# Cross-attention with layer norms, then top-2 routed mixture of SwiGLU experts

A Trainium2 kernel in raw Bass, and a series of changes to it. Each change is traced through the code, then its result is given.

The first stage, `attend_and_route`, loops over four batches with `Fori`, and inside each pass walks two units of four 128-row tiles in the order of `SCHEDULE`. The tensor engine transposes and multiplies into the PSUM buffers `ring`, `simp` and `rout`, the scalar engine evacuates `ring` and takes exponentials, VectorE does statistics, scaling and routing, and Pool computes reciprocal square roots and scatters routing records into `table`. The second stage, `experts`, loops over `SLOTS` slots of up to three row blocks each: Pool gathers rows, the tensor engine multiplies split weights into `p1`, `p3` and `acc`, and Pool adds the scaled result to the output by indirect DMA. Inside the loops the order between engines is an explicit semaphore count, mostly written as a multiple of the loop variable plus a step inside the pass. `Chain` numbers the steps that an engine waits for on its own semaphore.

## The inputs

The reference program's inputs, by name, type and shape:

~~~text
x: float32 [4, 1024, 1024]
ctx_512: float32 [4, 1024, 256]
L0_xattn_W_k: float32 [256, 256]
L0_xattn_b_k: float32 [256]
L0_xattn_ln_gamma: float32 [1024]
L0_xattn_ln_beta: float32 [1024]
L0_ffn_gate_w: float32 [1024, 8]
L0_ffn_w1: float32 [8, 1024, 3584]
L0_ffn_w2: float32 [8, 3584, 1024]
L0_ffn_w3: float32 [8, 1024, 3584]
~~~

## The kernel

This version passes the check below. Parts that the changes do not touch are left out, as marked.

~~~python
import concourse.bass as bass
from concourse import mybir
from contextlib import ExitStack
F32 = mybir.dt.float32
F32R = mybir.dt.float32r
I32 = mybir.dt.int32
U32 = mybir.dt.uint32
ALU = mybir.AluOpType
ACT = mybir.ActivationFunctionType
AX = mybir.AxisListType
P = 128
BATCH, SEQ, D = 4, 1024, 1024
CD = 256
E, M = 8, 3584
T = BATCH * SEQ
KT = D // P
MT = M // P
BANK = 512
UNIT = 4
UNITS = SEQ // (UNIT * P)
BT = SEQ // P
LIST = T
NOROW = T
SB = 3
PADROW = E * LIST
TAB = E * LIST + 4 * P
SLOTS = (2 * T // P + E + 2 * E) // SB
META = 32
assert SLOTS < META
LN_EPS, SIM_EPS = 1e-5, 1e-6
SIM_SCALE = 1024 ** -0.5
def wait_apart(eng, sem, value, met):
    value = eng.snap(value) if not isinstance(value, int) else value
    eng.wait_ge(*met)
    eng.wait_ge(sem, value)
class Chain:
    def __init__(self, eng, sem, base, per_pass):
        self.eng, self.sem, self.base, self.n, self.per_pass = eng, sem, base, 0, per_pass
    def __call__(self, ins, met=None):
        self.n += 1
        ins.then_inc(self.sem, 1)
        if met:
            wait_apart(self.eng, self.sem, self.base + self.n, met)
        else:
            self.eng.wait_ge(self.sem, self.base + self.n)
    def close(self):
        assert self.n == self.per_pass, (self.n, self.per_pass)
def attend_and_route(nc, x, ctx_in, W_k, b_k, gamma, beta, gate_w, x1_out, x2_rows, table, meta):
    RING_PRE = 2
    RING_B = 12 + UNITS * 18
    with ExitStack() as st:
        def sb(name, shape, dt=F32):
            return st.enter_context(nc.sbuf_tensor(name, shape, dt))
        def sem(name):
            return st.enter_context(nc.semaphore(name))
        xin = sb("xin", [P, UNITS, UNIT, D])
        ctxt = sb("ctxt", [P, BT, CD])
        wk_in = sb("wk_in", [P, 2, CD])
        wkT = sb("wkT", [P, 2, CD])
        bk_row = sb("bk_row", [1, CD])
        ones_row = sb("ones_row", [1, BANK])
        gam = sb("gam", [P, D])
        bet = sb("bet", [P, D])
# ... lines 64 to 73 left out
        z = sb("z", [P, 2, D])
        x1 = sb("x1", [P, 2, D])
        x2 = sb("x2", [P, 2, D])
        x2T = sb("x2T", [P, 2, KT, P])
        st_a = sb("st_a", [P, UNIT, 2, 6])
        mv_a = sb("mv_a", [P, UNIT, 2])
        rs_a = sb("rs_a", [P, UNIT])
        st_s = sb("st_s", [P, 2, 2, 6])
        mv_s = sb("mv_s", [P, 2, 2])
        rs_s = sb("rs_s", [P, 2])
        st_b = sb("st_b", [P, 2, 2, 6])
        mv_b = sb("mv_b", [P, 2, 2])
        rs_b = sb("rs_b", [P, 2])
        ve = sb("ve", [P, 12])
        mhalf = sb("mhalf", [P, UNIT])
        leps = sb("leps", [P, UNIT])
        seps = sb("seps", [P, 1])
        nmx = sb("nmx", [P, 2])
        esum = sb("esum", [P, 2])
        rsum = sb("rsum", [P, 2])
        lg = sb("lg", [P, BT, E])
        pr = sb("pr", [P, BT, E])
        t0 = sb("t0", [P, BT, E])
        oh1 = sb("oh1", [P, BT, E])
        oh2 = sb("oh2", [P, BT, E])
        both = sb("both", [P, BT, E])
# ... lines 100 to 119 left out
        ring = st.enter_context(nc.psum_tensor("ring", [P, 2, BANK], F32))
        simp = st.enter_context(nc.psum_tensor("simp", [P, 2, D], F32))
        rout = st.enter_context(nc.psum_tensor("rout", [P, BANK], F32))
        lgp = rout[:, 0:BT * E].rearrange("p (t e) -> p t e", e=E)
        rkp = rout[:, BT * E:2 * BT * E].rearrange("p (t e) -> p t e", e=E)
        totp = rout[:, 2 * BT * E:2 * BT * E + E]
        s_const = sem("s_const")
        s_pool = sem("s_pool")
        s_mask = sem("s_mask")
        s_init = sem("s_init")
        s_ctx = sem("s_ctx")
        s_xin = [sem(f"s_xin{i}") for i in range(UNITS)]
        s_ring = sem("s_ring")
        s_ev = sem("s_ev")
# ... lines 134 to 151 left out
        s_rk = sem("s_rk")
        s_rec = sem("s_rec")
        s_scat = sem("s_scat")
        s_dv = sem("s_dv")
        s_pq = sem("s_pq")
        xr = x.rearrange("b (t p) d -> (b t) p d", p=P)
        outr = x1_out.rearrange("b (t p) d -> (b t) p d", p=P)
# ... lines 159 to 161 left out
        def _(sp):
            sp.dma_start(wk_in[:, :, :], W_k.rearrange("(a p) c -> p a c", p=P)).then_inc(s_const, 16)
            sp.dma_start(bk_row[:, :], b_k.rearrange("(a n) -> a n", a=1)).then_inc(s_const, 16)
            sp.dma_start(gam[:, :], gamma.partition_broadcast(P)).then_inc(s_const, 16)
            sp.dma_start(bet[:, :], beta.partition_broadcast(P)).then_inc(s_const, 16)
            sp.dma_start(gw[:, :, :], gate_w.rearrange("(k p) e -> p k e", p=P)).then_inc(s_const, 16)
            with sp.Fori(0, BATCH) as b:
                sp.wait_ge(s_ev, b * RING_B)
                sp.dma_start(ctxt[:, :, :],
                             ctx_in[bass.ds(b, 1)].rearrange("b (t p) c -> p (b t) c", p=P)).then_inc(s_ctx, 16)
                for u in range(UNITS):
                    sp.wait_ge(s_x1, b * BT)
                    sp.dma_start(xin[:, u, :, :], xr[bass.ds(b * BT + u * UNIT, UNIT)].rearrange(
                        "t p d -> p t d")).then_inc(s_xin[u], 16)
                for t in range(BT):
                    sp.wait_ge(s_x1, b * BT + t + 1)
                    sp.dma_start(outr[bass.ds(b * BT + t, 1)].rearrange("t p d -> (t p) d"),
                                 x1[:, t % 2, :]).then_inc(s_st[t % 2], 16)
                    sp.wait_ge(s_x2, b * BT + t + 1)
                    sp.dma_start(x2r[bass.ds(b * BT + t, 1)].rearrange("t p d -> (t p) d"),
                                 x2[:, t % 2, :]).then_inc(s_st[t % 2], 16)
            for i in range(2):
                sp.wait_ge(s_st[i], BATCH * BT // 2 * 32)
        @block.gpsimd
        def _(pool):
            step = Chain(pool, s_pool, 0, 13)
            nc.gpsimd.memset(leps[:, :], LN_EPS).then_inc(s_mask, 1)
            nc.gpsimd.memset(seps[:, :], SIM_EPS / SIM_SCALE ** 2).then_inc(s_mask, 1)
            nc.gpsimd.memset(onesm[:, :], 1.0).then_inc(s_mask, 1)
            nc.gpsimd.memset(zrow[:, :], 0.0).then_inc(s_mask, 1)
            nc.gpsimd.memset(ones_row[:, :], 1.0).then_inc(s_mask, 1)
            nc.gpsimd.memset(mhalf[:, :], -0.5).then_inc(s_mask, 1)
            step(nc.gpsimd.memset(ident[:, :], 1.0))
            step(nc.gpsimd.affine_select(out=ident[:, :], in_=ident[:, :], compare_op=ALU.is_equal, fill=0.0,
                                         base=0, pattern=[[1, P]], channel_multiplier=-1))
            step(nc.gpsimd.memset(before[:, :], 1.0))
            step(nc.gpsimd.affine_select(out=before[:, :], in_=before[:, :], compare_op=ALU.is_gt, fill=0.0,
                                         base=0, pattern=[[1, P]], channel_multiplier=-1))
            step(nc.gpsimd.iota(pref[:, :], [[-1, E]], base=E, channel_multiplier=0))
            step(nc.gpsimd.tensor_copy(preff[:, :], pref[:, :]))
            step(nc.gpsimd.tensor_scalar(eidf[:, :], preff[:, :], -1.0, float(E), ALU.mult, ALU.add))
            step(nc.gpsimd.tensor_scalar(ebase[:, :], eidf[:, :], float(LIST), None, ALU.mult))
            step(nc.gpsimd.tensor_copy(lbase[:, :], ebase[:, :]))
            step(nc.gpsimd.iota(rowid[:, :], [[P, BT]], base=0, channel_multiplier=1))
            step(nc.gpsimd.iota(sidx[:, :, :], [[1, META], [0, E]], base=0, channel_multiplier=0))
            step(nc.gpsimd.iota(empty[:, :, 0:1], [[0, TAB // P], [0, 1]], base=NOROW, channel_multiplier=0))
            step(nc.gpsimd.iota(empty[:, :, 1:2], [[0, TAB // P], [0, 1]], base=0, channel_multiplier=0))
            step.close()
            pool.dma_start(table.rearrange("(p n) c -> p (n c)", p=P),
                           empty[:, :, :].rearrange("p n c -> p (n c)")).then_inc(s_init, 16)
            pool.wait_ge(s_mask, 6)
            pool.dma_start(x2_rows[T:T + 1, :], zrow[:, :]).then_inc(s_init, 16)
            pool.wait_ge(s_init, 32)
            with pool.Fori(0, BATCH) as b:
                step = Chain(pool, s_pq, b * (UNITS * (1 + UNIT * 2)), UNITS * (1 + UNIT * 2))
                def sim_rstd(t):
                    pool.wait_ge(s_mvs, b * BT + t + 1)
                    step(nc.gpsimd.tensor_tensor(ve[:, 4 + t % 2:5 + t % 2], mv_s[:, t % 2, 1:2], seps[:, :],
                                                 ALU.add))
                    nc.gpsimd.tensor_tensor(rs_s[:, t % 2:t % 2 + 1], ve[:, 4 + t % 2:5 + t % 2], mhalf[:, 0:1],
                                            ALU.pow).then_inc(s_rss, 1)
                def row_rstd(t):
                    pool.wait_ge(s_mvb, b * BT + t + 1)
                    step(nc.gpsimd.tensor_tensor(ve[:, 8 + t % 2:9 + t % 2], mv_b[:, t % 2, 1:2], leps[:, 0:1],
                                                 ALU.add))
                    nc.gpsimd.tensor_tensor(rs_b[:, t % 2:t % 2 + 1], ve[:, 8 + t % 2:9 + t % 2], mhalf[:, 0:1],
                                            ALU.pow).then_inc(s_rsb, 1)
                for u in range(UNITS):
                    pool.wait_ge(s_mva, b * UNITS + u + 1)
                    step(nc.gpsimd.tensor_tensor(ve[:, 0:UNIT], mv_a[:, :, 1], leps[:, :], ALU.add))
                    nc.gpsimd.tensor_tensor(rs_a[:, :], ve[:, 0:UNIT], mhalf[:, :], ALU.pow).then_inc(s_rsa, 1)
                    for what, t in SCHEDULE:
                        if what == "stats":
                            sim_rstd(u * UNIT + t)
                        elif what == "x1":
                            row_rstd(u * UNIT + t)
                step.close()
                wait_apart(pool, s_rec, b + 1, (s_init, 32))
                for c in range(2):
                    for t in range(BT):
                        pool.indirect_dma_start(
                            out=table, out_offset=bass.IndirectOffsetOnAxis(ap=posi[:, c, t:t + 1], axis=0),
                            in_=rec[:, c, t, :], in_offset=None).then_inc(s_scat, 16)
            pool.wait_ge(s_scat, BATCH * 2 * BT * 16)
        @block.tensor
        def _(pe):
            pe.wait_ge(s_pool, 2)
            pe.wait_ge(s_mask, 6)
            pe.wait_ge(s_const, 80)
            for dc in range(2):
                for c in range(2):
                    mm = pe.transpose(ring[:, dc, c * P:(c + 1) * P], wk_in[:, dc, c * P:(c + 1) * P], ident[:, :])
                mm.then_inc(s_ring, 1)
            with pe.Fori(0, BATCH) as b:
                g0 = b * RING_B + RING_PRE
                n = 0
                pe.wait_ge(s_ctx, 16 * b + 16)
# ... lines 259 to 266 left out
                for dc in range(2):
                    for jh in range(2):
                        pe.wait_ge(s_ev, g0 + max(n - 1, 4))
                        o = ring[:, n % 2, :]
                        for c in range(2):
                            pe.matmul(o, wkT[:, c, dc * P:(dc + 1) * P], ctxT[:, c, jh * BANK:(jh + 1) * BANK],
                                      start=(c == 0), stop=False)
                        pe.matmul(o, bk_row[:, dc * P:(dc + 1) * P], ones_row[:, :], start=False,
# ... lines 275 to 286 left out
                for u in range(UNITS):
# ... lines 288 to 305 left out
                    pe.wait_ge(s_ev, g0 + n)
                    def sim(t):
                        pe.wait_ge(s_z1, b * BT + t - 1 if t >= 2 else b * BT)
                        for h in range(2):
                            for dc in range(2):
                                mm = pe.matmul(simp[:, t % 2, h * BANK:(h + 1) * BANK],
                                               oT[:, dc, (t % UNIT) * P:(t % UNIT + 1) * P],
                                               kvT[:, dc, h * BANK:(h + 1) * BANK], start=(dc == 0), stop=(dc == 1))
                        mm.then_inc(s_sim, 1)
                    sim(u * UNIT)
                    sim(u * UNIT + 1)
                    for t in range(u * UNIT, u * UNIT + UNIT):
                        if t % UNIT + 2 < UNIT:
                            sim(t + 2)
                        pe.wait_ge(s_x2, b * BT + t + 1)
                        for h in range(2):
                            pe.wait_ge(s_ev, g0 + n - 1)
                            for j in range(4):
                                k = 4 * h + j
                                mm = pe.transpose(ring[:, n % 2, j * P:(j + 1) * P],
                                                  x2[:, t % 2, k * P:(k + 1) * P], ident[:, :])
                            mm.then_inc(s_ring, 1)
                            n += 1
                        if t == 0:
                            pe.wait_ge(s_rec, b)
                        pe.wait_ge(s_ev, g0 + n)
                        for k in range(KT):
                            mm = pe.matmul(lgp[:, t, :], x2T[:, t % 2, k, :], gw[:, k, :], start=(k == 0),
                                           stop=(k == KT - 1))
                        mm.then_inc(s_lg, 1)
                assert n == RING_B
                pe.wait_ge(s_both, b + 1)
                for t in range(BT):
                    for q in range(t + 1):
                        pe.matmul(rkp[:, t, :], before[:, :] if q == t else onesm[:, :], both[:, q, :],
                                  start=(q == 0), stop=(q == t))
                for t in range(BT):
                    mm = pe.matmul(totp, onesm[:, :], both[:, t, :], start=(t == 0), stop=(t == BT - 1))
                mm.then_inc(s_rk, 1)
        @block.scalar
        def _(act):
            def put(out, in_):
                nc.scalar.activation(out, in_, ACT.Copy).then_inc(s_ev, 1)
            for dc in range(2):
                act.wait_ge(s_ring, dc + 1)
                put(wkT[:, :, dc * P:(dc + 1) * P], ring[:, dc, 0:2 * P].rearrange("p (c j) -> p c j", c=2))
            with act.Fori(0, BATCH) as b:
                g0 = b * RING_B + RING_PRE
                n = 0
                for c in range(2):
                    for jh in range(2):
                        act.wait_ge(s_ring, g0 + n + 1)
                        put(ctxT[:, c, jh * BANK:(jh + 1) * BANK], ring[:, n % 2, :])
                        n += 1
                for dc in range(2):
                    for jh in range(2):
                        act.wait_ge(s_ring, g0 + n + 1)
                        put(kvT[:, dc, jh * BANK:(jh + 1) * BANK], ring[:, n % 2, :])
                        n += 1
                for q in range(BT // 2):
                    act.wait_ge(s_ring, g0 + n + 1)
                    put(kv[:, 2 * q:2 * q + 2, :], ring[:, n % 2, :].rearrange("p (h c) -> p h c", h=2))
                    n += 1
                for u in range(UNITS):
                    for t in range(UNIT):
                        for h in range(2):
                            act.wait_ge(s_ring, g0 + n + 1)
                            put(pT[:, 4 * h:4 * h + 4, t * P:(t + 1) * P],
                                ring[:, n % 2, :].rearrange("p (k i) -> p k i", k=4))
                            n += 1
                    for dc in range(2):
                        act.wait_ge(s_ring, g0 + n + 1)
                        put(oT[:, dc, :], ring[:, n % 2, :])
                        n += 1
                    for what, t in SCHEDULE:
                        t += u * UNIT
                        if what == "scores":
                            act.wait_ge(s_nmx, b * BT + t + 1)
                            nc.scalar.activation(z[:, t % 2, :], z[:, t % 2, :], ACT.Exp, bias=nmx[:, t % 2:t % 2 + 1],
                                                 accum_out=esum[:, t % 2:t % 2 + 1]).then_inc(s_exp, 1)
                        elif what == "x2":
                            for h in range(2):
                                act.wait_ge(s_ring, g0 + n + 1)
                                put(x2T[:, t % 2, 4 * h:4 * h + 4, :],
                                    ring[:, n % 2, :].rearrange("p (k i) -> p k i", k=4))
                                n += 1
                act.wait_ge(s_lgr, b + 1)
                nc.scalar.activation(pr[:, :, :], lg[:, :, :], ACT.Exp).then_inc(s_pe, 1)
        @block.vector
        def _(dve):
            V = nc.vector
            dve.wait_ge(s_pool, 13)
            dve.wait_ge(s_const, 80)
            with dve.Fori(0, BATCH) as b:
                step = Chain(dve, s_dv, b * DV_STEPS, DV_STEPS)
                def stats(t):
                    dve.wait_ge(s_sim, b * BT + t + 1)
                    V.bn_stats(st_s[:, t % 2, 0, :], simp[:, t % 2, 0:BANK])
                    step(V.bn_stats(st_s[:, t % 2, 1, :], simp[:, t % 2, BANK:D]), met=(s_const, 80))
                    V.bn_aggr(mv_s[:, t % 2, :], st_s[:, t % 2, :, :].rearrange("p a s -> p (a s)")
                              ).then_inc(s_mvs, 1)
                def scores(t):
                    dve.wait_ge(s_mvs, b * BT + t + 1)
                    zt = z[:, t % 2, :]
                    V.scalar_tensor_tensor(out=zt, in0=simp[:, t % 2, :], scalar=mv_s[:, t % 2, 0:1], in1=gam[:, :],
                                           op0=ALU.subtract, op1=ALU.mult).then_inc(s_z1, 1)
                    dve.wait_ge(s_rss, b * BT + t + 1)
                    dve.wait_ge(s_z1, b * BT + t + 1)
                    step(V.scalar_tensor_tensor(out=zt, in0=zt, scalar=rs_s[:, t % 2:t % 2 + 1], in1=bet[:, :],
                                                op0=ALU.mult, op1=ALU.add))
                    V.tensor_reduce(nmx[:, t % 2:t % 2 + 1], zt, AX.X, ALU.max, negate=True).then_inc(s_nmx, 1)
                def x1_tile(u, t):
                    g = u * UNIT + t
                    dve.wait_ge(s_exp, b * BT + g + 1)
                    step(V.reciprocal(rsum[:, g % 2:g % 2 + 1], esum[:, g % 2:g % 2 + 1]))
                    if g >= 2:
                        dve.wait_ge(s_st[g % 2], b * (BT // 2 * 32) + 32 * (g // 2))
                    else:
                        dve.wait_ge(s_st[g % 2], b * (BT // 2 * 32))
                    V.scalar_tensor_tensor(out=x1[:, g % 2, :], in0=z[:, g % 2, :], scalar=rsum[:, g % 2:g % 2 + 1],
                                           in1=xin[:, u, t, :], op0=ALU.mult, op1=ALU.add).then_inc(s_x1, 1)
                    dve.wait_ge(s_x1, b * BT + g + 1)
                    V.bn_stats(st_b[:, g % 2, 0, :], x1[:, g % 2, 0:BANK])
                    step(V.bn_stats(st_b[:, g % 2, 1, :], x1[:, g % 2, BANK:D]), met=(s_const, 80))
                    V.bn_aggr(mv_b[:, g % 2, :], st_b[:, g % 2, :, :].rearrange("p a s -> p (a s)")
                              ).then_inc(s_mvb, 1)
                def x2_tile(g):
                    dve.wait_ge(s_mvb, b * BT + g + 1)
                    dve.wait_ge(s_rsb, b * BT + g + 1)
                    dve.wait_ge(s_lg, b * BT + max(g - 1, 0))
                    V.tensor_scalar(x2[:, g % 2, :], x1[:, g % 2, :], mv_b[:, g % 2, 0:1], rs_b[:, g % 2:g % 2 + 1],
                                    ALU.subtract, ALU.mult).then_inc(s_x2, 1)
                for u in range(UNITS):
                    dve.wait_ge(s_xin[u], b * 16 + 16)
                    for t in range(UNIT):
                        V.bn_stats(st_a[:, t, 0, :], xin[:, u, t, 0:BANK])
                        last = V.bn_stats(st_a[:, t, 1, :], xin[:, u, t, BANK:D])
                    step(last, met=(s_const, 80))
                    for t in range(UNIT):
                        last = V.bn_aggr(mv_a[:, t, :], st_a[:, t, :, :].rearrange("p a s -> p (a s)"))
                    last.then_inc(s_mva, 1)
                    dve.wait_ge(s_mva, b * UNITS + u + 1)
                    dve.wait_ge(s_rsa, b * UNITS + u + 1)
                    for t in range(UNIT):
                        g = 12 + u * 18 + 2 * t - 4 + RING_PRE
                        if t >= 2:
                            dve.wait_ge(s_ring, b * RING_B + g + 2)
                        elif u == 1:
                            dve.wait_ge(s_ring, b * RING_B + 12 + 8 + RING_PRE)
                        else:
                            dve.wait_ge(s_ring, b * RING_B)
                        V.tensor_scalar(pn[:, t % 2, :], xin[:, u, t, :], mv_a[:, t, 0:1], rs_a[:, t:t + 1],
                                        ALU.subtract, ALU.mult).then_inc(s_pn, 1)
                    for what, t in SCHEDULE:
                        if what == "stats":
                            stats(u * UNIT + t)
                        elif what == "scores":
                            scores(u * UNIT + t)
                        elif what == "x1":
                            x1_tile(u, t)
                        else:
                            x2_tile(u * UNIT + t)
                def wide(a):
                    return a.unsqueeze(2).to_broadcast([P, BT, E])
                def pref_b():
                    return preff[:, :].unsqueeze(1).to_broadcast([P, BT, E])
# ... lines 472 to 474 left out
                dve.wait_ge(s_pe, b + 1)
                step(V.tensor_reduce(msum[:, :], pr[:, :, :], AX.X, ALU.add))
                step(V.reciprocal(m2[:, :], msum[:, :]))
                step(V.tensor_tensor(pr[:, :, :], pr[:, :, :], wide(m2[:, :]), ALU.mult))
                def choose(top, onehot):
                    step(V.tensor_reduce(top, pr[:, :, :], AX.X, ALU.max))
                    step(V.tensor_tensor(t0[:, :, :], pr[:, :, :], wide(top), ALU.is_equal))
                    step(V.tensor_tensor(t0[:, :, :], t0[:, :, :], pref_b(), ALU.mult))
                    step(V.tensor_reduce(mk[:, :], t0[:, :, :], AX.X, ALU.max))
                    step(V.tensor_tensor(onehot, t0[:, :, :], wide(mk[:, :]), ALU.is_equal))
                choose(m1[:, :], oh1[:, :, :])
                step(V.scalar_tensor_tensor(out=pr[:, :, :], in0=oh1[:, :, :], scalar=-2.0, in1=pr[:, :, :],
                                            op0=ALU.mult, op1=ALU.add))
                choose(m2[:, :], oh2[:, :, :])
                V.tensor_tensor(both[:, :, :], oh1[:, :, :], oh2[:, :, :], ALU.add).then_inc(s_both, 1)
                step(V.tensor_tensor(msum[:, :], m1[:, :], m2[:, :], ALU.add))
                step(V.reciprocal(mk[:, :], msum[:, :]))
# ... lines 492 to 501 left out
                step(V.tensor_scalar(rowid[:, :], rowid[:, :], float(SEQ), None, ALU.add))
                V.tensor_copy(posi[:, :, :], posf[:, :, :]).then_inc(s_rec, 1)
                step.close()
            step = Chain(dve, s_dv, BATCH * DV_STEPS, 38)
# ... lines 506 to 527 left out
            def by_slot(a):
                return a[0:1, :].unsqueeze(1).to_broadcast([1, META, E])
# ... lines 530 to 549 left out
            step(V.tensor_scalar(pl, metaf[:, 1, :], float(2 * P - PADROW), None, ALU.add))
            V.tensor_tensor(pl, pl, is3, ALU.mult).then_inc(s_dv, 1)
            dve.wait_ge(s_dv, BATCH * DV_STEPS + 39)
            V.tensor_scalar(metaf[:, 2, :], pl, float(PADROW), None, ALU.add).then_inc(s_dv, 1)
            dve.wait_ge(s_dv, BATCH * DV_STEPS + 40)
            V.tensor_copy(meta[:, :, :], metaf[:, :, :]).then_inc(s_dv, 1)
            step.close()
SCHEDULE = [("stats", 0), ("stats", 1), ("scores", 0), ("scores", 1), ("x1", 0), ("stats", 2), ("x2", 0),
            ("scores", 2), ("x1", 1), ("stats", 3), ("x2", 1), ("scores", 3), ("x1", 2), ("x2", 2), ("x1", 3),
            ("x2", 3)]
DV_STEPS = UNITS * (1 + UNIT * 4) + 1 + 3 + 5 + 1 + 5 + 2 + 2 + 1 + 4 + 2
def experts(nc, w1, w3, w2, out, x2_rows, table, meta):
    STEP4 = MT // 4 - 1
    with ExitStack() as st:
        def sb(name, shape, dt=F32):
            return st.enter_context(nc.sbuf_tensor(name, shape, dt))
        def sem(name):
            return st.enter_context(nc.semaphore(name))
# ... lines 568 to 584 left out
        p1 = st.enter_context(nc.psum_tensor("p1", [P, BANK], F32))
        p3 = st.enter_context(nc.psum_tensor("p3", [P, BANK], F32))
        acc = st.enter_context(nc.psum_tensor("acc", [P, SB, D], F32))
# ... lines 588 to 614 left out
        block = st.enter_context(nc.Block())
        def slot_value(eng, row, s, most):
            return eng.value_load(meta[0:1, row, bass.ds(s, 1)], min_val=0, max_val=most)
        @block.sync
        def _(sp):
            def load(e, pair, parity, s):
                if not (isinstance(pair, int) and pair == 0 and isinstance(s, int)):
                    sp.wait_ge(s_lo13, s * MT + pair * 2 - 2)
                sp.dma_start(raw13[parity][:, 0], w1v[bass.ds(e, 1), :, :, bass.ds(pair * 2 * P, 2 * P)].rearrange(
                    "e p k m -> (e p) k m")).then_inc(s_raw13[parity], 16)
                sp.dma_start(raw13[parity][:, 1], w3v[bass.ds(e, 1), :, :, bass.ds(pair * 2 * P, 2 * P)].rearrange(
                    "e p k m -> (e p) k m")).then_inc(s_raw13[parity], 16)
                if not (isinstance(pair, int) and pair == 0 and isinstance(s, int)):
                    sp.wait_ge(s_lo2, s * MT + pair * 2 - 2)
                sp.dma_start(raw2[parity][:, :, :], w2v[bass.ds(e, 1), :, bass.ds(pair * 2, 2), :].rearrange(
                    "e p m d -> (e p) m d")).then_inc(s_raw2[parity], 16)
            e0 = slot_value(sp, 0, 0, E - 1)
            load(e0, 0, 0, 0)
            with sp.Fori(0, SLOTS) as s:
                nb = slot_value(sp, 3, s, SB)
                with sp.If(nb >= 2):
                    e = slot_value(sp, 0, s, E - 1)
                    with sp.Fori(0, MT // 4 - 1) as i:
                        load(e, i * 2 + 1, 1, s)
                        load(e, i * 2 + 2, 0, s)
                    load(e, MT // 2 - 1, 1, s)
                nxt = slot_value(sp, 3, s + 1, SB)
                with sp.If(nxt >= 2):
                    e = slot_value(sp, 0, s + 1, E - 1)
                    load(e, 0, 0, s + 1)
        @block.scalar
        def _(act):
            def split13(s, fills, par4):
                j, half = par4 // 2, par4 % 2
                act.wait_ge(s_raw13[j], (s * (MT // 4) + fills) * 32)
                nc.scalar.activation(hi13[par4 % 2][:, :, :, :].rearrange("p a k c -> p (a k) c"),
                                     raw13[j][:, :, :, half * P:(half + 1) * P].rearrange("p a k c -> p (a k) c"),
                                     ACT.Copy).then_inc(s_hi13, 1)
            def tile(s, base, q, quad, last):
                g = s * MT + base
                if not last:
                    act.wait_ge(s_h3, g + q)
                    split13(s, quad + (1 if q == 3 else 0), (q + 1) % 4)
                act.wait_ge(s_h1, g + q + 1)
                act.wait_ge(s_hid, g + q)
                nc.scalar.activation(sil[:, :], p1[:, 0:SB * P], ACT.Silu).then_inc(s_sil, 1)
                act.wait_ge(s_raw2[q // 2], (s * (MT // 4) + quad) * 16)
                nc.scalar.activation(hi2[q % 2][:, :], raw2[q // 2][:, q % 2, :], ACT.Copy).then_inc(s_hi2, 1)
                act.wait_ge(s_hid, g + q + 1)
                nc.scalar.activation(hhi[q % 2][:, :], hid[:, :], ACT.Copy).then_inc(s_hhi, 1)
            def rows_split(n):
                for q in range(2 * SB):
                    blk, k = q // 2, 4 * (q % 2)
                    act.wait_ge(s_t, n * (2 * SB) + q + 1)
                    nc.scalar.activation(xhi[:, k:k + 4, blk * P:(blk + 1) * P],
                                         (p1, p3)[q % 2][:, :].rearrange("p (k i) -> p k i", k=4),
                                         ACT.Copy).then_inc(s_thi, 1)
            rows_split(0)
            split13(0, 1, 0)
            with act.Fori(0, SLOTS) as s:
                nb = slot_value(act, 3, s, SB)
                nxt = slot_value(act, 3, s + 1, SB)
                with act.If(nb >= 2):
                    with act.Fori(0, STEP4) as i:
                        for q in range(4):
                            tile(s, i * 4, q, i + 1, False)
                    for q in range(4):
                        tile(s, STEP4 * 4, q, STEP4 + 1, q == 3)
                    rows_split(s + 1)
                with act.If(nxt >= 2):
                    split13(s + 1, 1, 0)
                with act.If(nb >= 2):
                    act.wait_ge(s_ids, s * 32 + 32)
                    act.wait_ge(s_out, s + 1)
                    act.wait_ge(s_sc, s * (SB * 16))
                    for j in range(SB):
                        last = nc.scalar.activation(y[:, j, 0:BANK], acc[:, j, 0:BANK], ACT.Copy,
                                                    scale=id_s[:, j, 1:2].bitcast(F32))
                    last.then_inc(s_ya, 1)
        @block.vector
        def _(dve):
            V = nc.vector
            def split13(s, m, par4):
                j, half = par4 // 2, par4 % 2
                g = s * MT + m
                dve.wait_ge(s_hi13, g + 1)
                V.tensor_tensor(lo13[par4 % 2][:, :, :, :].rearrange("p a k c -> p (a k) c"),
                                raw13[j][:, :, :, half * P:(half + 1) * P].rearrange("p a k c -> p (a k) c"),
                                hi13[par4 % 2][:, :, :, :].rearrange("p a k c -> p (a k) c").bitcast(F32),
                                ALU.subtract).then_inc(s_lo13, 1)
            def tile(s, base, q, last):
                g = s * MT + base
                if not last:
                    split13(s, base + (q + 1), (q + 1) % 4)
                dve.wait_ge(s_h3, g + q + 1)
                dve.wait_ge(s_sil, g + q + 1)
                dve.wait_ge(s_hlo, g + q)
                V.tensor_tensor(hid[:, :], sil[:, :], p3[:, 0:SB * P], ALU.mult).then_inc(s_hid, 1)
                dve.wait_ge(s_hi2, g + q + 1)
                V.tensor_tensor(lo2[q % 2][:, :], raw2[q // 2][:, q % 2, :], hi2[q % 2][:, :].bitcast(F32),
                                ALU.subtract).then_inc(s_lo2, 1)
                dve.wait_ge(s_hhi, g + q + 1)
                V.tensor_tensor(hlo[q % 2][:, :], hid[:, :], hhi[q % 2][:, :].bitcast(F32),
                                ALU.subtract).then_inc(s_hlo, 1)
            def rows_split(n):
                for q in range(2 * SB):
                    blk, k = q // 2, 4 * (q % 2)
                    dve.wait_ge(s_thi, n * (2 * SB) + q + 1)
                    V.tensor_tensor(xlo[:, k:k + 4, blk * P:(blk + 1) * P],
                                    (p1, p3)[q % 2][:, :].rearrange("p (k i) -> p k i", k=4),
                                    xhi[:, k:k + 4, blk * P:(blk + 1) * P].bitcast(F32),
                                    ALU.subtract).then_inc(s_tlo, 1)
            rows_split(0)
            split13(0, 0, 0)
            with dve.Fori(0, SLOTS) as s:
                nb = slot_value(dve, 3, s, SB)
                nxt = slot_value(dve, 3, s + 1, SB)
                with dve.If(nb >= 2):
                    with dve.Fori(0, STEP4) as i:
                        for q in range(4):
                            tile(s, i * 4, q, False)
                    for q in range(4):
                        tile(s, STEP4 * 4, q, q == 3)
                    rows_split(s + 1)
                with dve.If(nxt >= 2):
                    split13(s + 1, 0, 0)
                with dve.If(nb >= 2):
                    dve.wait_ge(s_ids, s * 32 + 32)
                    dve.wait_ge(s_out, s + 1)
                    dve.wait_ge(s_sc, s * (SB * 16))
                    for j in range(SB):
                        last = V.tensor_scalar(y[:, j, BANK:D], acc[:, j, BANK:D], id_s[:, j, 1:2].bitcast(F32), None,
                                               ALU.mult)
                    last.then_inc(s_yd, 1)
        @block.tensor
        def _(pe):
            def hidden(s, m, par, nb, after_rows):
# ... lines 752 to 758 left out
                for a, (bank, done) in enumerate(((p1, s_h1), (p3, s_h3))):
# ... lines 760 to 766 left out
                    mm.then_inc(done, 1)
            def down(s, m, par, nb, first, last, blocks=None):
                g = s * MT + m
                pe.wait_ge(s_hlo, g + 1)
                pe.wait_ge(s_lo2, g + 1)
                for j in blocks if blocks is not None else range(nb):
                    for h in range(2):
                        o = acc[:, j, h * BANK:(h + 1) * BANK]
                        rows, cols = slice(j * P, (j + 1) * P), slice(h * BANK, (h + 1) * BANK)
                        pe.matmul(o, hhi[par][:, rows], hi2[par][:, cols], start=first, stop=False)
                        pe.matmul(o, hhi[par][:, rows], lo2[par][:, cols], start=False, stop=False)
                        mm = pe.matmul(o, hlo[par][:, rows], hi2[par][:, cols], start=False, stop=last)
                return mm
            def turn(n, q, first=False):
                blk, k = q // 2, 4 * (q % 2)
                if q == 0:
                    pe.wait_ge(s_xg, n * (SB * 16) + SB * 16)
                if q >= 2:
                    pe.wait_ge(s_tlo, n * (2 * SB) + q - 1)
                elif not first:
                    pe.wait_ge((s_sil, s_hid)[q], n * MT)
                for j in range(4):
                    mm = pe.transpose((p1, p3)[q % 2][:, j * P:(j + 1) * P], xg[:, blk, (k + j) * P:(k + j + 1) * P],
                                      ident[:, :])
                mm.then_inc(s_t, 1)
            def slot(s, nb):
                hidden(s, 0, 0, nb, True)
                hidden(s, 1, 1, nb, False)
                pe.wait_ge(s_ya, s)
                pe.wait_ge(s_yd, s)
                down(s, 0, 0, nb, True, False)
                with pe.Fori(0, MT // 2 - 1) as i:
# ... lines 799 to 809 left out
                turn(s + 1, 5)
            pe.wait_ge(s_id, 2)
            for h in range(2):
                for c in range(4):
                    pe.transpose(acc[:, SB - 1, h * BANK + c * P:h * BANK + (c + 1) * P], ident[:, :], ident[:, :])
            for q in range(2 * SB):
                turn(0, q, first=True)
            with pe.Fori(0, SLOTS) as s:
# ... lines 818 to 820 left out
                with pe.If(nb == 2):
                    slot(s, 2)
        @block.gpsimd
        def _(pool):
            pool.memset(ident[:, :], 1.0).then_inc(s_id, 1)
            pool.wait_ge(s_id, 1)
            nc.gpsimd.affine_select(out=ident[:, :], in_=ident[:, :], compare_op=ALU.is_equal, fill=0.0,
                                    base=0, pattern=[[1, P]], channel_multiplier=-1).then_inc(s_id, 1)
            def records(s, to, done):
                place = slot_value(pool, 1, s, E * LIST)
                third = slot_value(pool, 2, s, E * LIST)
                pool.dma_start(to[:, 0:2, :], table[bass.ds(place, 2 * P), :].rearrange("(j p) c -> p j c", p=P)
                               ).then_inc(done, 16)
                pool.dma_start(to[:, 2, :], table[bass.ds(third, P), :]).then_inc(done, 16)
            def gather(n):
                records(n, id_g, s_idg)
                wait_apart(pool, s_idg, n * 32 + 32, (s_id, 2))
                for j in range(SB):
                    pool.indirect_dma_start(out=xg[:, j, :], out_offset=None, in_=x2_rows,
                                            in_offset=bass.IndirectOffsetOnAxis(ap=id_g[:, j, 0:1], axis=0)
                                            ).then_inc(s_xg, 16)
            gather(0)
            with pool.Fori(0, SLOTS) as s:
                nb = slot_value(pool, 3, s, SB)
                with pool.If(nb >= 2):
                    pool.wait_ge(s_t, s * (2 * SB) + 2 * SB)
                    pool.wait_ge(s_xg, s * (SB * 16) + SB * 16)
                    gather(s + 1)
                    records(s, id_s, s_ids)
                    pool.wait_ge(s_ids, s * 32 + 32)
                    pool.wait_ge(s_ya, s + 1)
                    wait_apart(pool, s_yd, s + 1, (s_id, 2))
                    for j in range(SB):
                        pool.indirect_dma_start(
                            out=out_rows, out_offset=bass.IndirectOffsetOnAxis(ap=id_s[:, j, 0:1], axis=0),
                            in_=y[:, j, :], in_offset=None, compute_op=ALU.add, bounds_check=T - 1,
                            oob_is_err=False).then_inc(s_sc, 16)
                        wait_apart(pool, s_sc, s * (SB * 16) + (j + 1) * 16, (s_id, 2))
def moe_kernel(nc, x, ctx_in, W_k, b_k, gamma, beta, gate_w, w1, w2, w3, out):
    x2_rows = nc.dram_tensor("x2_rows", [T + 1, D], F32, kind="Internal").ap()
    table = nc.dram_tensor("table", [TAB, 2], I32, kind="Internal").ap()
    with nc.sbuf_tensor("meta", [1, 4, META], I32) as meta:
        attend_and_route(nc, x, ctx_in, W_k, b_k, gamma, beta, gate_w, out, x2_rows, table, meta)
        experts(nc, w1, w3, w2, out, x2_rows, table, meta)
_INS = ['x', 'ctx_512', 'L0_xattn_W_k', 'L0_xattn_b_k', 'L0_xattn_ln_gamma', 'L0_xattn_ln_beta', 'L0_ffn_gate_w',
        'L0_ffn_w1', 'L0_ffn_w2', 'L0_ffn_w3']
def kernel(**inputs):
# ... lines 868 to 872 left out
    for name in _INS:
        a = _np.ascontiguousarray(inputs[name])
        arrays[f"in_{name}"] = a
        args.append(nc.dram_tensor(f"in_{name}", a.shape, mybir.dt.from_np(a.dtype), kind="ExternalInput").ap())
    args.append(nc.dram_tensor("out_x", (BATCH, SEQ, D), F32, kind="ExternalOutput").ap())
# ... lines 878 to 881 left out
~~~

## The check

Each version is built for the chip and then run in the instruction-level simulator with its race detector on. The run must end, and the outputs must be finite and agree with the reference within bounds. A version can fail by a data race (a PSUM bank conflict among them), a semaphore race, a deadlock, NaN or inf, wrong values, a read of memory that it has not written, or a refusal by the build. The simulator fills memory that was never written with NaN and refuses most reads of bytes that still belong to an earlier tile.

## Change 1, to the kernel above

~~~diff
--- before.py
+++ after.py
@@ -29,20 +29,13 @@
 assert SLOTS < META
 LN_EPS, SIM_EPS = 1e-5, 1e-6
 SIM_SCALE = 1024 ** -0.5
-def wait_apart(eng, sem, value, met):
-    value = eng.snap(value) if not isinstance(value, int) else value
-    eng.wait_ge(*met)
-    eng.wait_ge(sem, value)
 class Chain:
     def __init__(self, eng, sem, base, per_pass):
         self.eng, self.sem, self.base, self.n, self.per_pass = eng, sem, base, 0, per_pass
-    def __call__(self, ins, met=None):
+    def __call__(self, ins):
         self.n += 1
         ins.then_inc(self.sem, 1)
-        if met:
-            wait_apart(self.eng, self.sem, self.base + self.n, met)
-        else:
-            self.eng.wait_ge(self.sem, self.base + self.n)
+        self.eng.wait_ge(self.sem, self.base + self.n)
     def close(self):
         assert self.n == self.per_pass, (self.n, self.per_pass)
 def attend_and_route(nc, x, ctx_in, W_k, b_k, gamma, beta, gate_w, x1_out, x2_rows, table, meta):
@@ -236,7 +229,8 @@
                         elif what == "x1":
                             row_rstd(u * UNIT + t)
                 step.close()
-                wait_apart(pool, s_rec, b + 1, (s_init, 32))
+                pool.wait_ge(s_rec, b + 1)
+                pool.wait_ge(s_init, 32)
                 for c in range(2):
                     for t in range(BT):
                         pool.indirect_dma_start(
@@ -394,6 +388,8 @@
         @block.vector
         def _(dve):
             V = nc.vector
+            def loaded():
+                dve.wait_ge(s_const, 80)
             dve.wait_ge(s_pool, 13)
             dve.wait_ge(s_const, 80)
             with dve.Fori(0, BATCH) as b:
@@ -401,7 +397,8 @@
                 def stats(t):
                     dve.wait_ge(s_sim, b * BT + t + 1)
                     V.bn_stats(st_s[:, t % 2, 0, :], simp[:, t % 2, 0:BANK])
-                    step(V.bn_stats(st_s[:, t % 2, 1, :], simp[:, t % 2, BANK:D]), met=(s_const, 80))
+                    step(V.bn_stats(st_s[:, t % 2, 1, :], simp[:, t % 2, BANK:D]))
+                    loaded()
                     V.bn_aggr(mv_s[:, t % 2, :], st_s[:, t % 2, :, :].rearrange("p a s -> p (a s)")
                               ).then_inc(s_mvs, 1)
                 def scores(t):
@@ -426,7 +423,8 @@
                                            in1=xin[:, u, t, :], op0=ALU.mult, op1=ALU.add).then_inc(s_x1, 1)
                     dve.wait_ge(s_x1, b * BT + g + 1)
                     V.bn_stats(st_b[:, g % 2, 0, :], x1[:, g % 2, 0:BANK])
-                    step(V.bn_stats(st_b[:, g % 2, 1, :], x1[:, g % 2, BANK:D]), met=(s_const, 80))
+                    step(V.bn_stats(st_b[:, g % 2, 1, :], x1[:, g % 2, BANK:D]))
+                    loaded()
                     V.bn_aggr(mv_b[:, g % 2, :], st_b[:, g % 2, :, :].rearrange("p a s -> p (a s)")
                               ).then_inc(s_mvb, 1)
                 def x2_tile(g):
@@ -440,7 +438,8 @@
                     for t in range(UNIT):
                         V.bn_stats(st_a[:, t, 0, :], xin[:, u, t, 0:BANK])
                         last = V.bn_stats(st_a[:, t, 1, :], xin[:, u, t, BANK:D])
-                    step(last, met=(s_const, 80))
+                    step(last)
+                    loaded()
                     for t in range(UNIT):
                         last = V.bn_aggr(mv_a[:, t, :], st_a[:, t, :, :].rearrange("p a s -> p (a s)"))
                     last.then_inc(s_mva, 1)
@@ -834,7 +833,8 @@
                 pool.dma_start(to[:, 2, :], table[bass.ds(third, P), :]).then_inc(done, 16)
             def gather(n):
                 records(n, id_g, s_idg)
-                wait_apart(pool, s_idg, n * 32 + 32, (s_id, 2))
+                pool.wait_ge(s_idg, n * 32 + 32)
+                pool.wait_ge(s_id, 2)
                 for j in range(SB):
                     pool.indirect_dma_start(out=xg[:, j, :], out_offset=None, in_=x2_rows,
                                             in_offset=bass.IndirectOffsetOnAxis(ap=id_g[:, j, 0:1], axis=0)
@@ -849,13 +849,14 @@
                     records(s, id_s, s_ids)
                     pool.wait_ge(s_ids, s * 32 + 32)
                     pool.wait_ge(s_ya, s + 1)
-                    wait_apart(pool, s_yd, s + 1, (s_id, 2))
+                    pool.wait_ge(s_yd, s + 1)
                     for j in range(SB):
+                        pool.wait_ge(s_id, 2)
                         pool.indirect_dma_start(
                             out=out_rows, out_offset=bass.IndirectOffsetOnAxis(ap=id_s[:, j, 0:1], axis=0),
                             in_=y[:, j, :], in_offset=None, compute_op=ALU.add, bounds_check=T - 1,
                             oob_is_err=False).then_inc(s_sc, 16)
-                        wait_apart(pool, s_sc, s * (SB * 16) + (j + 1) * 16, (s_id, 2))
+                        pool.wait_ge(s_sc, s * (SB * 16) + (j + 1) * 16)
 def moe_kernel(nc, x, ctx_in, W_k, b_k, gamma, beta, gate_w, w1, w2, w3, out):
     x2_rows = nc.dram_tensor("x2_rows", [T + 1, D], F32, kind="Internal").ap()
     table = nc.dram_tensor("table", [TAB, 2], I32, kind="Internal").ap()
~~~

The change removes `wait_apart` and the `met` argument of `Chain`, and writes the two waits out in turn, the data semaphore now first at most sites, with `loaded()` repeating the `s_const` wait. Two things are to be checked: whether each `bn_aggr` still starts only after the `bn_stats` results it reads are complete, and whether each `indirect_dma_start` still starts only after its index buffer and data are complete.

In `stats` and `x1_tile` the first `V.bn_stats` carries no increment and the second goes through `step`, which adds `then_inc(self.sem, 1)` and waits for `self.base + self.n`, the count of `s_dv` steps up to that one. The unit statistics issue eight `bn_stats` and pass the last to `step`. The Trainium skill's page "VectorE: DVE Perf Modes" states that in the cases it measured a semaphore, or one intervening VectorE op, removed the stale read of an earlier result. The last `bn_stats` has the semaphore, and the wait for its increment covers each earlier `bn_stats` too, since VectorE's queue is strict FIFO, so `bn_aggr` reads finished values. `loaded()` asks for 80, five loads of 16, already awaited at the block's head.

The table scatter stands behind `pool.wait_ge(s_rec, b + 1)`, the same count as before, reached by the `posi` copy of that pass. `records` adds 32 to `s_idg`, and `gather` waits for `n * 32 + 32` before using `id_g`. The output scatter follows `s_ids` at `s * 32 + 32` and `s_ya` and `s_yd` at `s + 1`, which cover `id_s` and both halves of `y`. Every indirect DMA keeps its order.

Verdict: it passes the check.

Result: the version passed the check.

## Change 2, on top of change 1

~~~diff
--- before.py
+++ after.py
@@ -79,8 +79,6 @@
         rs_b = sb("rs_b", [P, 2])
         ve = sb("ve", [P, 12])
         mhalf = sb("mhalf", [P, UNIT])
-        leps = sb("leps", [P, UNIT])
-        seps = sb("seps", [P, 1])
         nmx = sb("nmx", [P, 2])
         esum = sb("esum", [P, 2])
         rsum = sb("rsum", [P, 2])
@@ -178,8 +176,6 @@
         @block.gpsimd
         def _(pool):
             step = Chain(pool, s_pool, 0, 13)
-            nc.gpsimd.memset(leps[:, :], LN_EPS).then_inc(s_mask, 1)
-            nc.gpsimd.memset(seps[:, :], SIM_EPS / SIM_SCALE ** 2).then_inc(s_mask, 1)
             nc.gpsimd.memset(onesm[:, :], 1.0).then_inc(s_mask, 1)
             nc.gpsimd.memset(zrow[:, :], 0.0).then_inc(s_mask, 1)
             nc.gpsimd.memset(ones_row[:, :], 1.0).then_inc(s_mask, 1)
@@ -202,26 +198,28 @@
             step.close()
             pool.dma_start(table.rearrange("(p n) c -> p (n c)", p=P),
                            empty[:, :, :].rearrange("p n c -> p (n c)")).then_inc(s_init, 16)
-            pool.wait_ge(s_mask, 6)
+            pool.wait_ge(s_mask, 4)
             pool.dma_start(x2_rows[T:T + 1, :], zrow[:, :]).then_inc(s_init, 16)
             pool.wait_ge(s_init, 32)
             with pool.Fori(0, BATCH) as b:
-                step = Chain(pool, s_pq, b * (UNITS * (1 + UNIT * 2)), UNITS * (1 + UNIT * 2))
+                step = Chain(pool, s_pq, b * (UNITS * (1 + UNIT * 3)), UNITS * (1 + UNIT * 3))
                 def sim_rstd(t):
                     pool.wait_ge(s_mvs, b * BT + t + 1)
-                    step(nc.gpsimd.tensor_tensor(ve[:, 4 + t % 2:5 + t % 2], mv_s[:, t % 2, 1:2], seps[:, :],
-                                                 ALU.add))
-                    nc.gpsimd.tensor_tensor(rs_s[:, t % 2:t % 2 + 1], ve[:, 4 + t % 2:5 + t % 2], mhalf[:, 0:1],
-                                            ALU.pow).then_inc(s_rss, 1)
+                    step(nc.gpsimd.tensor_scalar(ve[:, 4 + t % 2:5 + t % 2], mv_s[:, t % 2, 1:2], SIM_SCALE ** 2,
+                                                 SIM_EPS, ALU.mult, ALU.add))
+                    step(nc.gpsimd.tensor_tensor(ve[:, 6 + t % 2:7 + t % 2], ve[:, 4 + t % 2:5 + t % 2],
+                                                 mhalf[:, 0:1], ALU.pow))
+                    nc.gpsimd.tensor_scalar(rs_s[:, t % 2:t % 2 + 1], ve[:, 6 + t % 2:7 + t % 2], SIM_SCALE, None,
+                                            ALU.mult).then_inc(s_rss, 1)
                 def row_rstd(t):
                     pool.wait_ge(s_mvb, b * BT + t + 1)
-                    step(nc.gpsimd.tensor_tensor(ve[:, 8 + t % 2:9 + t % 2], mv_b[:, t % 2, 1:2], leps[:, 0:1],
+                    step(nc.gpsimd.tensor_scalar(ve[:, 8 + t % 2:9 + t % 2], mv_b[:, t % 2, 1:2], LN_EPS, None,
                                                  ALU.add))
                     nc.gpsimd.tensor_tensor(rs_b[:, t % 2:t % 2 + 1], ve[:, 8 + t % 2:9 + t % 2], mhalf[:, 0:1],
                                             ALU.pow).then_inc(s_rsb, 1)
                 for u in range(UNITS):
                     pool.wait_ge(s_mva, b * UNITS + u + 1)
-                    step(nc.gpsimd.tensor_tensor(ve[:, 0:UNIT], mv_a[:, :, 1], leps[:, :], ALU.add))
+                    step(nc.gpsimd.tensor_scalar(ve[:, 0:UNIT], mv_a[:, :, 1], LN_EPS, None, ALU.add))
                     nc.gpsimd.tensor_tensor(rs_a[:, :], ve[:, 0:UNIT], mhalf[:, :], ALU.pow).then_inc(s_rsa, 1)
                     for what, t in SCHEDULE:
                         if what == "stats":
@@ -230,7 +228,6 @@
                             row_rstd(u * UNIT + t)
                 step.close()
                 pool.wait_ge(s_rec, b + 1)
-                pool.wait_ge(s_init, 32)
                 for c in range(2):
                     for t in range(BT):
                         pool.indirect_dma_start(
@@ -240,7 +237,7 @@
         @block.tensor
         def _(pe):
             pe.wait_ge(s_pool, 2)
-            pe.wait_ge(s_mask, 6)
+            pe.wait_ge(s_mask, 4)
             pe.wait_ge(s_const, 80)
             for dc in range(2):
                 for c in range(2):
@@ -398,7 +395,6 @@
                     dve.wait_ge(s_sim, b * BT + t + 1)
                     V.bn_stats(st_s[:, t % 2, 0, :], simp[:, t % 2, 0:BANK])
                     step(V.bn_stats(st_s[:, t % 2, 1, :], simp[:, t % 2, BANK:D]))
-                    loaded()
                     V.bn_aggr(mv_s[:, t % 2, :], st_s[:, t % 2, :, :].rearrange("p a s -> p (a s)")
                               ).then_inc(s_mvs, 1)
                 def scores(t):
@@ -424,7 +420,6 @@
                     dve.wait_ge(s_x1, b * BT + g + 1)
                     V.bn_stats(st_b[:, g % 2, 0, :], x1[:, g % 2, 0:BANK])
                     step(V.bn_stats(st_b[:, g % 2, 1, :], x1[:, g % 2, BANK:D]))
-                    loaded()
                     V.bn_aggr(mv_b[:, g % 2, :], st_b[:, g % 2, :, :].rearrange("p a s -> p (a s)")
                               ).then_inc(s_mvb, 1)
                 def x2_tile(g):
@@ -439,7 +434,6 @@
                         V.bn_stats(st_a[:, t, 0, :], xin[:, u, t, 0:BANK])
                         last = V.bn_stats(st_a[:, t, 1, :], xin[:, u, t, BANK:D])
                     step(last)
-                    loaded()
                     for t in range(UNIT):
                         last = V.bn_aggr(mv_a[:, t, :], st_a[:, t, :, :].rearrange("p a s -> p (a s)"))
                     last.then_inc(s_mva, 1)
@@ -834,7 +828,6 @@
             def gather(n):
                 records(n, id_g, s_idg)
                 pool.wait_ge(s_idg, n * 32 + 32)
-                pool.wait_ge(s_id, 2)
                 for j in range(SB):
                     pool.indirect_dma_start(out=xg[:, j, :], out_offset=None, in_=x2_rows,
                                             in_offset=bass.IndirectOffsetOnAxis(ap=id_g[:, j, 0:1], axis=0)
@@ -851,7 +844,6 @@
                     pool.wait_ge(s_ya, s + 1)
                     pool.wait_ge(s_yd, s + 1)
                     for j in range(SB):
-                        pool.wait_ge(s_id, 2)
                         pool.indirect_dma_start(
                             out=out_rows, out_offset=bass.IndirectOffsetOnAxis(ap=id_s[:, j, 0:1], axis=0),
                             in_=y[:, j, :], in_offset=None, compute_op=ALU.add, bounds_check=T - 1,
~~~

The change replaces `leps` and `seps` by immediates in `tensor_scalar`, computes `rs_s` in three Pool instructions, lowers the `s_mask` waits to 4, and drops repeated waits on `s_const`, `s_init` and `s_id`. Two things are to be checked: whether an `s_mask` count of 4 covers every memset whose buffer is read behind it, and whether each `s_pq` wait in `sim_rstd` and `row_rstd` matches the increments made by then.

Four memsets still carry `.then_inc(s_mask, 1)`: `onesm`, `zrow`, `ones_row` and `mhalf`. Their total is 4, so a wait for 4 passes only when all four are complete. Pool reads `zrow` by DMA and `mhalf` in each `ALU.pow` after `pool.wait_ge(s_mask, 4)`, and the tensor engine reads `onesm` and `ones_row` after `pe.wait_ge(s_mask, 4)`. The three lines that read `leps` and `seps` now take immediates. With v for the variance, `(v * SIM_SCALE ** 2 + SIM_EPS) ** -0.5 * SIM_SCALE` equals `(v + SIM_EPS / SIM_SCALE ** 2) ** -0.5`, so `rs_s` keeps its value.

Per unit, `s_pq` gets one step for `ve[:, 0:UNIT]`, two from each of four `sim_rstd` calls and one from each of four `row_rstd` calls: 1 + 8 + 4 = 13. Two units give 26, which equals `UNITS * (1 + UNIT * 3)`, so the base of each pass equals the increments of the passes before it and every wait names the step just issued. Columns 4 and 5, 6 and 7, and 8 and 9 of `ve` stay apart.

The dropped waits on `s_const` and `s_init` repeat waits ahead of their loops, and `ident`, which `s_id` guards, is read by the tensor engine behind its own `pe.wait_ge(s_id, 2)`.

Verdict: it passes the check.

Result: the version passed the check.

## Change 3, on top of change 2

~~~diff
--- before.py
+++ after.py
@@ -79,6 +79,8 @@
         rs_b = sb("rs_b", [P, 2])
         ve = sb("ve", [P, 12])
         mhalf = sb("mhalf", [P, UNIT])
+        leps = sb("leps", [P, UNIT])
+        seps = sb("seps", [P, 1])
         nmx = sb("nmx", [P, 2])
         esum = sb("esum", [P, 2])
         rsum = sb("rsum", [P, 2])
@@ -176,6 +178,8 @@
         @block.gpsimd
         def _(pool):
             step = Chain(pool, s_pool, 0, 13)
+            nc.gpsimd.memset(leps[:, :], LN_EPS).then_inc(s_mask, 1)
+            nc.gpsimd.memset(seps[:, :], SIM_EPS / SIM_SCALE ** 2).then_inc(s_mask, 1)
             nc.gpsimd.memset(onesm[:, :], 1.0).then_inc(s_mask, 1)
             nc.gpsimd.memset(zrow[:, :], 0.0).then_inc(s_mask, 1)
             nc.gpsimd.memset(ones_row[:, :], 1.0).then_inc(s_mask, 1)
@@ -306,8 +310,6 @@
                     sim(u * UNIT)
                     sim(u * UNIT + 1)
                     for t in range(u * UNIT, u * UNIT + UNIT):
-                        if t % UNIT + 2 < UNIT:
-                            sim(t + 2)
                         pe.wait_ge(s_x2, b * BT + t + 1)
                         for h in range(2):
                             pe.wait_ge(s_ev, g0 + n - 1)
@@ -324,6 +326,8 @@
                             mm = pe.matmul(lgp[:, t, :], x2T[:, t % 2, k, :], gw[:, k, :], start=(k == 0),
                                            stop=(k == KT - 1))
                         mm.then_inc(s_lg, 1)
+                        if t % UNIT + 2 < UNIT:
+                            sim(t + 2)
                 assert n == RING_B
                 pe.wait_ge(s_both, b + 1)
                 for t in range(BT):
@@ -385,8 +389,6 @@
         @block.vector
         def _(dve):
             V = nc.vector
-            def loaded():
-                dve.wait_ge(s_const, 80)
             dve.wait_ge(s_pool, 13)
             dve.wait_ge(s_const, 80)
             with dve.Fori(0, BATCH) as b:
~~~

The change restores `leps` and `seps` with their two memsets on `s_mask`, moves `sim(t + 2)` behind the `s_lg` matmuls of tile `t`, and deletes the unused `loaded`. Two things are to be checked: whether `ones_row` and `mhalf` are complete before their readers run behind the `s_mask` waits for 4, and whether the `s_sim` and `s_x2` waits can all be met in the order of `SCHEDULE`.

Six memsets now add to `s_mask`, in the order `leps`, `seps`, `onesm`, `zrow`, `ones_row`, `mhalf`, so a count of 4 alone does not cover the last two. The tensor engine also passes `pe.wait_ge(s_pool, 2)`, raised by the `ident` memset and `affine_select` queued behind all six. The Trainium skill's page "GPSIMD Engine Reference" states that an instruction completes when all eight cores are done, and that a core starts the next one after finishing its share. `ones_row` is therefore written, and Pool reads `mhalf` only after its thirteen `s_pool` steps. This place holds.

In `SCHEDULE`, `("stats", 2)` precedes `("x2", 0)`. In the first pass `sim(0)` and `sim(1)` bring `s_sim` to 2. VectorE finishes `x1_tile` for tile 0 and enters `stats(2)`, which needs `s_sim` at 3. The third increment is `sim(2)`, now behind `pe.wait_ge(s_x2, b * BT + t + 1)`, which needs 1 at tile 0. That increment belongs to `x2_tile(0)`, placed after `stats(2)` in VectorE's stream, so `s_x2` stays 0. Each engine waits for the other, and neither moves.

Verdict: it deadlocks.

Result: the version deadlocked.

~~~text
DeadlockException: Deadlock detected!
simulate(): machine quiescent with 9 timeline(s) still parked — deadlock:
  Core 0: DVE waits for PE, PE waits for DVE.
  The program has branches, so an instruction said to be still to come may never run.
  Core 0: DVE is stuck at I-1347 (BNStats, kernel.py:398): s_sim (Sem112) is 2 and must be >= 3. PE I-627 (Matmult, kernel.py:306) adds 1 on each pass of its loop, and PE is stuck in that loop at I-635; 7 more instructions would add to it.
  Core 0: PE is stuck at I-635 (RegisterAlu, just before kernel.py:318): s_x2 (Sem121) is 0 and must be >= 1. DVE I-1356 (TensorScalarPtr, kernel.py:431) would add 1, but comes 5 instructions after I-1347, where DVE is stuck; 7 more instructions would add to it.
[cut]
~~~
